# A change to a kernel

A Trainium2 kernel in raw Bass. Each change is traced through the code before it is run; then its result is given, and at the end why.

## The inputs

From the reference program:

~~~python
kernel_name = 'mk_rec_standalone_d1_rec_r8_1f0f46'
_drawn_inputs = setup_inputs
def setup_inputs(seed: int=0):
    np.random.seed(seed)
    _w = jnp.asarray
    def _rec_inputs():
        import jax
        import jax.numpy as jnp
        _rk = jax.random.key(seed)
        r_hist_items = -0.000161372 + 0.999968 * jax.random.normal(jax.random.fold_in(_rk, 1), (512, 200, 128), jnp.float32)
        r_hist_mask = jax.random.bernoulli(jax.random.fold_in(_rk, 2), 0.5013, (512, 200))
        r_hist_age_hours = jax.random.uniform(jax.random.fold_in(_rk, 3), (512, 200), jnp.float32, 0.0, 168)
        r_hist_popularity = jax.random.uniform(jax.random.fold_in(_rk, 4), (512, 200), jnp.float32, 0.0, 0.999999)
        return (r_hist_items, r_hist_mask, r_hist_age_hours, r_hist_popularity)
    r_hist_items, r_hist_mask, r_hist_age_hours, r_hist_popularity = _rec_inputs()
    def _L0_rec_setup():
        import jax, jax.numpy as jnp
        import numpy as np
        B, T, D = (512, 200, 128)
        K_SHORT = 5
        key = jax.random.key(seed)
        ks = jax.random.split(key, 8)
        hist_items = jax.random.normal(ks[0], (B, T, D), dtype=jnp.float32)
        hist_mask = jax.random.randint(ks[1], (B, T), 0, 2).astype(bool)
        hist_mask = hist_mask.at[:, 0].set(True)
        hist_age_hours = jax.random.uniform(ks[2], (B, T), dtype=jnp.float32) * 168.0
        hist_popularity = jax.random.uniform(ks[3], (B, T), dtype=jnp.float32)
        s = 1.0 / float(np.sqrt(D))
        Wq = jax.random.normal(ks[4], (D, D), dtype=jnp.float32) * s
        Wk = jax.random.normal(ks[5], (D, D), dtype=jnp.float32) * s
        Wv = jax.random.normal(ks[6], (D, D), dtype=jnp.float32) * s
        gate_w = jax.random.normal(ks[7], (1, 2), dtype=jnp.float32) * 0.5
        gate_b = jnp.zeros((1,), dtype=jnp.float32)
        ln_gamma = jnp.ones((D,), dtype=jnp.float32)
        ln_beta = jnp.zeros((D,), dtype=jnp.float32)
        decay_alpha = jnp.asarray(0.05, dtype=jnp.float32)
        return {'hist_items': hist_items, 'hist_mask': hist_mask, 'hist_age_hours': hist_age_hours, 'hist_popularity': hist_popularity, 'Wq': Wq, 'Wk': Wk, 'Wv': Wv, 'gate_w': gate_w, 'gate_b': gate_b, 'ln_gamma': ln_gamma, 'ln_beta': ln_beta, 'decay_alpha': decay_alpha}
    _L0_rec_all = _L0_rec_setup()
    _L0_rec_in = {k: v for k, v in _L0_rec_all.items() if k in ('Wq', 'Wk', 'Wv', 'gate_w', 'gate_b', 'ln_gamma', 'ln_beta', 'decay_alpha')}
    del _L0_rec_all
    return {'r_hist_items': r_hist_items, 'r_hist_mask': r_hist_mask, 'r_hist_age_hours': r_hist_age_hours, 'r_hist_popularity': r_hist_popularity, 'L0_rec_Wq': _L0_rec_in['Wq'], 'L0_rec_Wk': _L0_rec_in['Wk'], 'L0_rec_Wv': _L0_rec_in['Wv'], 'L0_rec_gate_w': _L0_rec_in['gate_w'], 'L0_rec_gate_b': _L0_rec_in['gate_b'], 'L0_rec_ln_gamma': _L0_rec_in['ln_gamma'], 'L0_rec_ln_beta': _L0_rec_in['ln_beta'], 'L0_rec_decay_alpha': _L0_rec_in['decay_alpha']}
def setup_inputs(seed=0):
    import zlib
    import numpy as np
    out = dict(_drawn_inputs(seed))
    spreads = {'L0_rec_ln_gamma': (1.0, 0.2), 'L0_rec_ln_beta': (0.0, 0.1)}
    factors = {'r_hist_popularity': 64.0, 'L0_rec_gate_w': 8.0}
    for name, (base, spread) in spreads.items():
        noise = np.random.default_rng([zlib.crc32(name.encode()), seed]).standard_normal(out[name].shape)
        drawn = base * np.exp(spread * noise) if base else spread * noise
        out[name] = jnp.asarray(drawn.astype(out[name].dtype))
    for name, factor in factors.items():
        out[name] = (out[name] * factor).astype(out[name].dtype)
    return out
~~~

## The kernel

This version passes the check below. Parts that the changes do not touch are left out, as marked.

~~~python
import concourse.bass as bass
from concourse import mybir
from concourse.alu_op_type import AluOpType as ALU
from contextlib import ExitStack
F32 = mybir.dt.float32
U8 = mybir.dt.uint8
I32 = mybir.dt.int32
U32 = mybir.dt.uint32
ACT = mybir.ActivationFunctionType
AX = mybir.AxisListType
NUSER, NITEM, D = 512, 200, 128
P = 128
LAST = 5
PU = 8
ROWS = NITEM // PU
TU = P // PU
NTILE = NUSER // TU
PAIR = 2
NPAIR = NTILE // PAIR
GP = 4
NGROUP = NPAIR // GP
SLOTS = GP * PAIR
PROWS = PAIR * ROWS
PUSERS = PAIR * TU
NPROD = (ROWS + 1) // 2
BIG = 3.0e38
SCALE = float(D) ** -0.5
DOTS = 14
VPROD = 4
GPROD = ROWS - DOTS - VPROD
GCHUNKS = ((0, GPROD // 2), (GPROD // 2, GPROD))
POOL_IDENT = 5
POOL_CONSTANTS = 21
def build(nc, items, mask, age, pop, Wq, Wk, Wv, gate_w, gate_b, gamma, beta, decay_alpha, out):
    items_t = items.rearrange("u t d -> (u t d)").rearrange("(g p n) -> g p n", p=P, n=ROWS * D)
    items_rows = items.rearrange("u t d -> (u t) d")
    mask_t = mask.rearrange("u t -> (u t)").rearrange("(g p r) -> p g r", p=P, r=ROWS)
# ... lines 38 to 41 left out
    with ctx:
        def sb(name, shape, dt=F32):
            return ctx.enter_context(nc.sbuf_tensor(name, shape, dt))
        def bank(name):
            return ctx.enter_context(nc.psum_tensor(name, [P, 512], F32))
        def sem(name):
            return ctx.enter_context(nc.semaphore(name))
        x = sb("x", [P, SLOTS, ROWS * D])
        wq, wk, wv = sb("wq", [P, D]), sb("wk", [P, D]), sb("wv", [P, D])
        wqk, wv_t = sb("wqk", [P, D]), sb("wv_t", [P, D])
        ident = sb("ident", [P, P])
        ones = sb("ones", [P, 1])
        own = sb("own", [P, TU])
        fold = sb("fold", [P, 2, PAIR, TU])
        unfold = sb("unfold", [PUSERS, PAIR, 2, 2, TU])
        spread = sb("spread", [P, 2, PAIR, TU, PU])
        gam, bet = sb("gam", [P, D]), sb("bet", [P, D])
        gw, gb, da = sb("gw", [P, 2]), sb("gb", [P, 1]), sb("da", [P, 1])
        mask_p = sb("mask_p", [P, NTILE, ROWS], U8)
# ... lines 61 to 68 left out
        rcnt = sb("rcnt", [PUSERS, NPAIR])
# ... lines 70 to 80 left out
        short = sb("short", [P, D])
        mblk = sb("mblk", [P, 2, PAIR, ROWS, TU])
        pblk = sb("pblk", [P, 2, PAIR, ROWS, TU])
        sums = sb("sums", [P, 2 * D])
        rcnt_rows = sb("rcnt_rows", [P, NPAIR])
        mean_p = sb("mean_p", [P, PAIR * P])
        query = sb("query", [P, 2, PAIR, D])
        vprod = sb("vprod", [P, PAIR, VPROD * D])
# ... lines 89 to 96 left out
        wts = sb("wts", [P, PAIR, ROWS])
        wsum = sb("wsum", [P, GP * PAIR])
        wsum_blk = sb("wsum_blk", [P, GP * PAIR, TU])
        wx = sb("wx", [P, 2 * D])
        rden = sb("rden", [P, 1])
        att, att_t = sb("att", [P, D]), sb("att_t", [P, D])
        user = sb("user", [P, D])
        bn = sb("bn", [P, 6])
        mv = sb("mv", [P, 2])
        vare, half, rstd = sb("vare", [P, 1]), sb("half", [P, 1]), sb("rstd", [P, 1])
        y0, y1 = sb("y0", [P, D]), sb("y1", [P, D])
        y = sb("y", [P, NGROUP, D])
        ps_sum = bank("ps_sum")
        ps_chain = bank("ps_chain")
        ps_max = bank("ps_max")
        ps_wx = bank("ps_wx")
        ps_group = bank("ps_group")
        ps_fin = bank("ps_fin")
        c_mean = ps_chain[:, 256:512]
        c_query = ps_chain[:, 0:PAIR * D]
        x_loaded = [sem(f"x_loaded{i}") for i in range(SLOTS)]
# ... lines 118 to 127 left out
        mblk_ready = sem("mblk_ready")
        sum_done, sum_copied = sem("sum_done"), sem("sum_copied")
        rcnt_ready, rcnt_spread, rcnt_rows_ready = sem("rcnt_ready"), sem("rcnt_spread"), sem("rcnt_rows_ready")
        mean_done, mean_copied = sem("mean_done"), sem("mean_copied")
# ... lines 132 to 137 left out
        exp_done, wts_ready, pblk_ready = sem("exp_done"), sem("wts_ready"), sem("pblk_ready")
        wx_done, wx_copied, wx_folded = sem("wx_done"), sem("wx_copied"), sem("wx_folded")
        wsum_ready, den_done, rden_ready, att_ready = (
            sem("wsum_ready"), sem("den_done"), sem("rden_ready"), sem("att_ready"))
# ... lines 142 to 148 left out
        def steps(eng, step, last_step, first=0):
            for k in range(first, GP):
                step(0, k)
            with eng.Fori(1, NGROUP) as g:
                for k in range(GP):
                    step(g, k)
            for s in range(NPAIR, last_step + 1):
                step(s // GP, s % GP)
        def has(s, back, n=NPAIR):
            return not isinstance(s, int) or 0 <= s - back < n
        def rows(i, a, b):
            return x[:, i, a * D:b * D].rearrange("p (r d) -> p r d", d=D)
        @block.sync
        def _(sp):
            def store(q):
                sp.wait_ge(y_ready, q + 1)
                sp.dma_start(out[bass.ds(q * P, P), :], y[:, bass.ds(q, 1), :].rearrange("p q d -> p (q d)")
                             ).then_inc(y_stored, 16)
            def step(g, k):
                s = g * GP + k
                if has(s, GP):
                    sp.wait_ge(wx_done, s - GP + 1)
                for t in range(PAIR):
                    i = k * PAIR + t
                    sp.dma_start(x[:, i, :], items_t[bass.ds(s * PAIR + t, 1), :, :].rearrange("g p n -> (g p) n")
                                 ).then_inc(x_loaded[i], 16)
            sp.dma_start(mask_p[:, :, :], mask_t).then_inc(ld_mask_p, 16)
            sp.dma_start(mask_s[:, :, :], mask_pairs).then_inc(ld_mask_s, 16)
            for dst, src in ((wq, Wq), (wk, Wk), (wv, Wv)):
                sp.dma_start(dst[:, :], src).then_inc(ld_weights, 16)
            sp.dma_start(mask_u[:, :, :], mask_n).then_inc(ld_mask_u, 16)
            sp.dma_start(gw[:, :], gate_w.broadcast_to([P, 2])).then_inc(ld_small, 16)
            for dst, src in ((da, decay_alpha), (gb, gate_b), (gam, gamma), (bet, beta)):
                sp.dma_start(dst[:, :], src.unsqueeze(0).broadcast_to([P, src.shape[0]])).then_inc(ld_small, 16)
            sp.dma_start(pop_u[:, :, :], pop_n).then_inc(ld_users, 16)
            sp.dma_start(age_u[:, :, :], age_n).then_inc(ld_users, 16)
            step(0, 0)
            sp.dma_start(age_p[:, :].rearrange("p (g r) -> p g r", r=ROWS), age_t).then_inc(ld_age_p, 16)
            steps(sp, step, NPAIR - 1, first=1)
            for q in range(NGROUP):
                store(q)
            sp.wait_ge(y_stored, 16 * NGROUP)
        @block.gpsimd
        def _(pool):
            made = [0]
            def link(ins):
                made[0] += 1
                ins.then_inc(pool_setup, 1)
                pool.wait_ge(pool_setup, made[0])
            def select(ap, op, pattern, base, mult, fill):
                link(nc.gpsimd.affine_select(out=ap, in_=ap, compare_op=op, fill=fill, base=base,
                                             pattern=pattern, channel_multiplier=mult))
            def build_mblk(s, k):
                if has(s, 2):
                    pool.wait_ge(sum_done, s - 1)
                for t in range(PAIR):
                    m = mask_f[:, bass.ds(s * PAIR + t, 1), :].rearrange("p g r -> p (g r)")
                    nc.gpsimd.tensor_tensor(mblk[:, k % 2, t, :, :], own[:, :].unsqueeze(1).broadcast_to([P, ROWS, TU]),
                                            m.unsqueeze(2).broadcast_to([P, ROWS, TU]), ALU.mult).then_inc(mblk_ready, 1)
            def build_pblk(s, k):
                pool.wait_ge(wts_ready, s * PAIR + PAIR)
                if has(s, 2):
                    pool.wait_ge(wx_done, s - 1)
                for t in range(PAIR):
                    nc.gpsimd.tensor_tensor(pblk[:, k % 2, t, :, :], own[:, :].unsqueeze(1).broadcast_to([P, ROWS, TU]),
                                            wts[:, t, :].unsqueeze(2).broadcast_to([P, ROWS, TU]), ALU.mult
                                            ).then_inc(pblk_ready, 1)
            def products(s, k, t):
                pool.wait_ge(query_ready, s + 1)
                if has(s, 1):
                    pool.wait_ge(gsums_done, (s - 1) * PAIR + t + 1)
                r0 = DOTS + VPROD
                for a, b in GCHUNKS:
                    nc.gpsimd.tensor_tensor(gprod[:, t, a * D:b * D].rearrange("p (r d) -> p r d", d=D),
                                            rows((k % GP) * PAIR + t, r0 + a, r0 + b),
                                            query[:, k % 2, t, :].unsqueeze(1).broadcast_to([P, b - a, D]),
                                            ALU.mult).then_inc(gprod_ready, 1)
            def inverse_deviation(q):
                pool.wait_ge(var_ready, q + 1)
                nc.gpsimd.tensor_tensor(rstd[:, :], vare[:, :], half[:, :], ALU.pow).then_inc(rstd_ready, 1)
            link(nc.gpsimd.memset(own[:, :], 1.0))
            select(own[:, :], ALU.is_ge, [[-PU, TU]], 0, 1, 0.0)
            select(own[:, :], ALU.is_ge, [[PU, TU]], PU - 1, -1, 0.0)
            link(nc.gpsimd.memset(ident[:, :], 0.0))
            select(ident[:, :], ALU.not_equal, [[-1, P]], 0, 1, 1.0)
            pool.wait_ge(mask_ready, 1)
            build_mblk(0, 0)
            link(nc.gpsimd.memset(fold[:, :, :, :].rearrange("p a t u -> p (a t u)"), 0.0))
            for rr in range(2):
                for h in range(2):
                    select(fold[:, rr, :, :], ALU.not_equal, [[-64, PAIR], [-1, TU]], -(32 * h + TU * rr), 1, 1.0)
            link(nc.gpsimd.memset(unfold[:, :, :, :, :].rearrange("q t h r u -> q (t h r u)"), 0.0))
            for h in range(2):
                for rr in range(2):
                    select(unfold[:, :, h, rr, :], ALU.not_equal, [[-TU, PAIR], [-1, TU]], 0, 1, 1.0)
            for rr in range(2):
                link(nc.gpsimd.tensor_copy(spread[:, rr, :, :, :].rearrange("p t u c -> p (t u) c"),
                                           fold[:, rr, :, :].rearrange("p t u -> p (t u)").unsqueeze(2)
                                           .broadcast_to([P, PUSERS, PU])))
            link(nc.gpsimd.iota(pos[:, :], [[1, NITEM]], base=0, channel_multiplier=0,
                                allow_small_or_imprecise_dtypes=True))
            link(nc.gpsimd.iota(user0[:, :], [[NITEM * P, NGROUP]], base=0, channel_multiplier=NITEM,
                                allow_small_or_imprecise_dtypes=True))
            link(nc.gpsimd.memset(ones[:, :], 1.0))
            link(nc.gpsimd.memset(half[:, :], -0.5))
            def gather(g, k):
                if k == 1:
                    if has(g, 1):
                        pool.wait_ge(short_part, g * LAST)
                    nc.gpsimd.tensor_copy(group_row[:, :], first_row[:, bass.ds(g, 1)]).then_inc(row_copied, 1)
                    pool.wait_ge(row_copied, g + 1)
                    pool.sem_inc(pool_passed, 1)
                for i in range(LAST)[2 * k - 2:2 * k]:
# ... lines 262 to 265 left out
            def step(g, k):
                s = g * GP + k
                if has(s, 0) and has(s, 1):
                    build_mblk(s, k)
                if k > 0 and has(s, 0):
                    gather(g, k)
                if has(s, 1):
                    for t in range(PAIR):
                        products(s - 1, k - 1, t)
                if has(s, 2):
                    build_pblk(s - 2, k)
                if k == 3 and has(g, 1, NGROUP):
                    inverse_deviation(g - 1)
            pool.wait_ge(rows_ready, 1)
            steps(pool, step, NPAIR + 3)
            assert made[0] == POOL_CONSTANTS
        @block.tensor
        def _(pe):
            def sum_rows(bank_, blk, i0, k, ms):
                for m0 in ms:
                    for t in range(PAIR):
                        for m in (m0, m0 + 1):
                            if m >= NPROD:
                                continue
                            n = min(2, ROWS - 2 * m)
                            c = 32 * (2 * t + m % 2)
                            w = blk[:, k % 2, t, 2 * m:2 * m + n, :].rearrange("p r u -> p (r u)")
                            ins = nc.tensor.matmul(bank_[c:c + n * TU, 0:n * D], w,
                                                   x[:, i0 + t, 2 * m * D:(2 * m + n) * D],
                                                   start=(m < 2), stop=(m >= NPROD - 2))
                return ins
            def mean_rows(src):
                for rr in range(2):
                    ins = nc.tensor.matmul(c_mean, src[:, rr * D:(rr + 1) * D],
                                           spread[:, rr, :, :, :].rearrange("p t u c -> p (t u c)"),
                                           start=(rr == 0), stop=(rr == 1))
                return ins
            def fold_rows(dst, src):
                for rr in range(2):
                    ins = nc.tensor.matmul(dst, fold[:, rr, :, :].rearrange("p t u -> p (t u)"),
                                           src[:, rr * D:(rr + 1) * D], start=(rr == 0), stop=(rr == 1))
                return ins
            M0 = list(range(0, NPROD, 2))
            def step(g, k):
                s = g * GP + k
                i_new, i_old = k * PAIR, ((k - 2) % GP) * PAIR
                if has(s, 0):
                    for t in range(PAIR):
                        pe.wait_ge(x_loaded[i_new + t], g * 16 + 16)
                    pe.wait_ge(mblk_ready, s * PAIR + PAIR)
                    if has(s, 1):
                        pe.wait_ge(sum_copied, s)
                    sum_rows(ps_sum, mblk, i_new, k, M0[:2])
                if has(s, 2):
                    pe.wait_ge(pmax_ready, s - 1)
                    if has(s, 3):
                        pe.wait_ge(exp_done, s - 2)
                    nc.tensor.transpose(ps_max[0:PAIR, 0:P], pmax[:, :], ident[:, :]).then_inc(pmax_turned, 1)
                if has(s, 0):
                    sum_rows(ps_sum, mblk, i_new, k, M0[2:4])
                if has(s, 2):
                    pe.wait_ge(nmax_ready, s - 1)
                    pe.sem_inc(pe_passed, 1)
                    nc.tensor.transpose(ps_max[:, P:P + PAIR], nmax[:, :], ident[0:PAIR, 0:PAIR]).then_inc(nmax_turned, 1)
                if k == 3 and has(g, 1, NGROUP):
                    pe.wait_ge(att_t_ready, g)
                    nc.tensor.matmul(ps_fin[:, 256:384], att_t[:, :], wv_t[:, :], start=True, stop=True
                                     ).then_inc(long_done, 1)
                if has(s, 0):
                    sum_rows(ps_sum, mblk, i_new, k, M0[4:]).then_inc(sum_done, 1)
                if has(s, 3):
                    pe.wait_ge(wx_copied, s - 2)
                    if k == 3 and has(g, 1):
                        pe.wait_ge(att_ready, g)
                    c = 32 * ((k - 3) % GP)
                    fold_rows(ps_group[c:c + PUSERS, 0:D], wx).then_inc(wx_folded, 1)
                if k == 2 and has(g, 1, NGROUP):
                    pe.wait_ge(wsum_ready, g)
                    nc.tensor.matmul(ps_fin[:, 0:1], wsum_blk[:, :, :].rearrange("p t u -> p (t u)"), ones[:, :],
                                     start=True, stop=True).then_inc(den_done, 1)
                if has(s, 0):
                    pe.wait_ge(sum_copied, s + 1)
                    if has(s, 1):
                        pe.wait_ge(query_ready, s)
                    mean_rows(sums).then_inc(mean_done, 1)
                if has(s, 2):
                    pe.wait_ge(pblk_ready, (s - 2) * PAIR + PAIR)
                    if has(s, 3):
                        pe.wait_ge(wx_copied, s - 2)
                    sum_rows(ps_wx, pblk, i_old, k, M0[:3])
                if has(s, 0):
                    pe.wait_ge(mean_copied, s + 1)
                    for t in range(PAIR):
                        ins = nc.tensor.matmul(c_query[:, t * D:(t + 1) * D], mean_p[:, t * P:(t + 1) * P], wqk[:, :],
                                               start=True, stop=True)
                    ins.then_inc(query_done, 1)
                if has(s, 2):
                    sum_rows(ps_wx, pblk, i_old, k, M0[3:]).then_inc(wx_done, 1)
                if k == 2 and has(g, 1, NGROUP):
                    pe.wait_ge(att_ready, g)
                    nc.tensor.transpose(ps_fin[:, 128:256], att[:, :], ident[:, :]).then_inc(att_turned, 1)
            pe.wait_ge(ld_weights, 48)
            pe.wait_ge(pool_setup, POOL_IDENT)
            nc.tensor.matmul(ps_fin[:, 0:D], wq[:, :], wk[:, :], start=True, stop=True)
            nc.tensor.transpose(ps_fin[:, 128:256], wv[:, :], ident[:, :]).then_inc(wqk_done, 1)
            pe.wait_ge(pool_setup, POOL_CONSTANTS)
            pe.wait_ge(wqk_ready, 2)
            pe.wait_ge(rcnt_ready, 1)
            nc.tensor.matmul(ps_fin[:, 0:NPAIR], unfold[:, :, :, :, :].rearrange("q t h r u -> q (t h r u)"), rcnt[:, :],
                             start=True, stop=True).then_inc(rcnt_spread, 1)
            steps(pe, step, NPAIR + 3)
        @block.scalar
        def _(act):
            def sum_products(s, k, t, which, a, b):
                prod, r0, n = (vprod, DOTS, VPROD) if which == "v" else (gprod, DOTS + VPROD, GPROD)
                if which == "v" and a == 0:
                    act.wait_ge(vprod_ready, s * PAIR + t + 1)
                    if has(s, 2):
                        act.wait_ge(kept_ready, s - 1)
                if which == "g":
                    act.wait_ge(gprod_ready, (s * PAIR + t) * len(GCHUNKS) + (1 if b <= GCHUNKS[0][1] else 2))
                for r in range(a, b):
                    src = prod[:, t, r * D:(r + 1) * D]
                    ins = nc.scalar.activation(src, src, ACT.Copy, accum_out=score[:, k % 2, t, r0 + r:r0 + r + 1])
                if b == n:
                    ins.then_inc(vsums_done if which == "v" else gsums_done, 1)
            def step(g, k):
                s = g * GP + k
                if has(s, 1):
                    sum_products(s - 1, k - 1, 0, "v", 0, VPROD)
                if has(s, 3):
                    act.wait_ge(wx_done, s - 2)
                    if has(s, 4):
                        act.wait_ge(wx_folded, s - 3)
                    nc.scalar.activation(wx[:, :], ps_wx[:, 0:2 * D], ACT.Copy).then_inc(wx_copied, 1)
                if has(s, 2):
                    act.wait_ge(nmax_turned, s - 1)
                    nc.scalar.activation(nmax_p[:, :], ps_max[:, P:P + PAIR], ACT.Copy).then_inc(nmax_copied, 1)
                    act.wait_ge(nmax_copied, s - 1)
                    for t in range(PAIR):
                        ins = nc.scalar.activation(ex[:, t, :], kept[:, t * ROWS:(t + 1) * ROWS], ACT.Exp,
                                                   bias=nmax_p[:, t:t + 1])
                    ins.then_inc(exp_done, 1)
                if has(s, 1):
                    sum_products(s - 1, k - 1, 1, "v", 0, VPROD)
                if has(s, 0):
                    act.wait_ge(sum_done, s + 1)
                    if has(s, 1):
                        act.wait_ge(mean_done, s)
                    nc.scalar.activation(sums[:, :], ps_sum[:, 0:2 * D], ACT.Copy, scale=rcnt_rows[:, bass.ds(s, 1)]
                                         ).then_inc(sum_copied, 1)
                if has(s, 1):
                    sum_products(s - 1, k - 1, 0, "g", 0, GCHUNKS[0][1])
                    sum_products(s - 1, k - 1, 0, "g", GCHUNKS[0][1], GPROD)
                if has(s, 0):
                    act.wait_ge(mean_done, s + 1)
                    nc.scalar.activation(mean_p[:, :], c_mean, ACT.Copy).then_inc(mean_copied, 1)
                if has(s, 1):
                    sum_products(s - 1, k - 1, 1, "g", 0, GCHUNKS[0][1])
                if has(s, 0):
                    act.wait_ge(query_done, s + 1)
                    if has(s, 2):
                        act.wait_ge(dots_done, (s - 1) * PAIR)
                        act.wait_ge(gprod_ready, (s - 1) * PAIR * len(GCHUNKS))
                    nc.scalar.activation(query[:, k % 2, :, :].rearrange("p t d -> p (t d)"), c_query, ACT.Copy
                                         ).then_inc(query_ready, 1)
                if has(s, 1):
                    sum_products(s - 1, k - 1, 1, "g", GCHUNKS[0][1], GPROD)
            act.wait_ge(sp_exp_in, 1)
            nc.scalar.activation(soft[:, 1:2], soft[:, 0:1], ACT.Exp).then_inc(sp_exp, 1)
            act.wait_ge(sp_ln_in, 1)
            nc.scalar.activation(soft[:, 3:4], soft[:, 2:3], ACT.Ln).then_inc(sp_ln, 1)
            act.wait_ge(rcnt_spread, 1)
            nc.scalar.activation(rcnt_rows[:, :], ps_fin[:, 0:NPAIR], ACT.Copy).then_inc(rcnt_rows_ready, 1)
            act.wait_ge(rcnt_rows_ready, 1)
            act.wait_ge(gate_in, 1)
            nc.scalar.activation(st[:, 12:14, :], st[:, 10:12, :], ACT.Exp).then_inc(gate_exp, 1)
            step(0, 0)
            act.wait_ge(alpha_ready, 1)
            act.wait_ge(ld_age_p, 16)
            nc.scalar.activation(decay[:, :], age_p[:, :], ACT.Exp, scale=soft[:, 5:6]).then_inc(decay_exp, 1)
            steps(act, step, NPAIR + 2, first=1)
        @block.vector
        def _(dve):
            made = [0]
            def link(ins):
                made[0] += 1
                ins.then_inc(dve_setup, 1)
                dve.wait_ge(dve_setup, made[0])
            V = nc.vector
            CNT, LOW, FIRST, DEN, RDEN, SPOP, SAGE, T0, T1, Z, ZNEG, ZABS, EZNEG, EZABS, GATE, GDIV = (
                st[:, n, :] for n in range(16))
            def setup_early():
# ... lines 459 to 462 left out
                link(V.tensor_scalar(rcnt[:, :], rcnt[:, :], 1e-6, None, ALU.add))
                V.reciprocal(rcnt[:, :], rcnt[:, :]).then_inc(rcnt_ready, 1)
                dve.wait_ge(ld_mask_u, 16)
                link(V.tensor_reduce(CNT, mask_u[:, :, :], AX.X, ALU.add))
                link(V.tensor_scalar(CNT, CNT, 1.0, None, ALU.max))
                link(V.tensor_scalar(LOW, CNT, -float(LAST), None, ALU.add))
                link(V.tensor_scalar(FIRST, LOW, 0.0, None, ALU.max))
                dve.wait_ge(pool_setup, POOL_CONSTANTS)
                V.tensor_tensor(first_row[:, :], FIRST, user0[:, :], ALU.add).then_inc(rows_ready, 1)
                dve.wait_ge(wqk_done, 1)
                V.tensor_scalar(wqk[:, :], ps_fin[:, 0:D], SCALE, None, ALU.mult).then_inc(wqk_ready, 1)
                V.tensor_copy(wv_t[:, :], ps_fin[:, 128:256]).then_inc(wqk_ready, 1)
            def setup_decay():
                dve.wait_ge(ld_small, 80)
                V.scalar_tensor_tensor(out=soft[:, 0:1], in0=da[:, :], scalar=-1.0, in1=da[:, :],
                                       op0=ALU.mult, op1=ALU.min).then_inc(sp_exp_in, 1)
                dve.wait_ge(sp_exp, 1)
                V.tensor_scalar(soft[:, 2:3], soft[:, 1:2], 1.0, None, ALU.add).then_inc(sp_ln_in, 1)
# ... lines 481 to 484 left out
            def setup_masked_decay():
                dve.wait_ge(mask_ready, 1)
                mp = mask_f[:, :, :].rearrange("p g r -> p (g r)")
                link(V.tensor_scalar(hide[:, :], mp, -1.0, BIG, ALU.add, ALU.mult))
                dve.wait_ge(decay_exp, 1)
                link(V.scalar_tensor_tensor(out=decay[:, :], in0=decay[:, :], scalar=1e-12, in1=mp,
                                            op0=ALU.add, op1=ALU.mult))
# ... lines 492 to 519 left out
            def short_term(g, i):
# ... lines 521 to 524 left out
                else:
                    dve.wait_ge(short_part, g * LAST + i)
                    ins = V.scalar_tensor_tensor(out=short[:, :], in0=taken[:, i, :], scalar=w, in1=short[:, :],
                                                 op0=ALU.mult, op1=ALU.add)
                ins.then_inc(short_part, 1)
            def mask_and_max(s, k):
                dve.wait_ge(vsums_done, s * PAIR + PAIR)
                dve.wait_ge(gsums_done, s * PAIR + PAIR)
                dve.wait_ge(dots_done, s * PAIR + PAIR)
                V.tensor_tensor(kept[:, :], score[:, k % 2, :, :].rearrange("p t r -> p (t r)"),
                                hide[:, bass.ds(s * PROWS, PROWS)], ALU.add).then_inc(kept_ready, 1)
                dve.wait_ge(kept_ready, s + 1)
                V.tensor_reduce(pmax[:, :], kept[:, :].rearrange("p (t r) -> p t r", t=PAIR), AX.X, ALU.max
                                ).then_inc(pmax_ready, 1)
            def user_max(s):
                dve.wait_ge(pmax_turned, s + 1)
                V.tensor_reduce(umax[:, :], ps_max[0:PAIR, 0:P].rearrange("t (u c) -> t u c", c=PU), AX.X, ALU.max
                                ).then_inc(umax_ready, 1)
                dve.wait_ge(umax_ready, s + 1)
                V.tensor_scalar(nmax[:, :].rearrange("t (u c) -> t u c", c=PU),
                                umax[:, :].unsqueeze(2).broadcast_to([PAIR, TU, PU]), -1.0, None, ALU.mult
                                ).then_inc(nmax_ready, 1)
            def weights(s, k):
                dve.wait_ge(exp_done, s + 1)
                if has(s, 1):
                    dve.wait_ge(pblk_ready, s * PAIR)
                for t in range(PAIR):
                    i = (k % GP) * PAIR + t
                    V.scalar_tensor_tensor(out=wts[:, t, :], in0=ex[:, t, :], scalar=1.0,
                                           in1=decay[:, bass.ds(s * PROWS + t * ROWS, ROWS)],
                                           op0=ALU.mult, op1=ALU.mult, accum_out=wsum[:, i:i + 1]).then_inc(wts_ready, 1)
            def products(s, k, t):
                dve.wait_ge(query_ready, s + 1)
                if has(s, 1):
                    dve.wait_ge(vsums_done, (s - 1) * PAIR + t + 1)
                V.tensor_tensor(vprod[:, t, :].rearrange("p (r d) -> p r d", d=D),
                                rows((k % GP) * PAIR + t, DOTS, DOTS + VPROD),
                                query[:, k % 2, t, :].unsqueeze(1).broadcast_to([P, VPROD, D]),
                                ALU.mult).then_inc(vprod_ready, 1)
            def dots(s, k, t, a, b):
                for r in range(a, b):
                    ins = V.scalar_tensor_tensor(out=junk_v[:, t, r, :], in0=x[:, (k % GP) * PAIR + t, r * D:(r + 1) * D],
                                                 scalar=1.0, in1=query[:, k % 2, t, :], op0=ALU.mult, op1=ALU.mult,
                                                 accum_out=score[:, k % 2, t, r:r + 1])
                if a < b == DOTS:
                    ins.then_inc(dots_done, 1)
            def finish_att(g):
                dve.wait_ge(den_done, g)
                V.reciprocal(rden[:, :], ps_fin[:, 0:1]).then_inc(rden_ready, 1)
                dve.wait_ge(rden_ready, g)
                dve.wait_ge(wx_folded, g * GP)
                V.tensor_scalar(att[:, :], ps_group[:, 0:D], rden[:, :], None, ALU.mult).then_inc(att_ready, 1)
            def finish_user(g):
                dve.wait_ge(long_done, g)
                dve.wait_ge(short_part, g * LAST)
                V.scalar_tensor_tensor(out=user[:, :], in0=ps_fin[:, 256:384], scalar=stay_[:, bass.ds(g - 1, 1)],
                                       in1=short[:, :], op0=ALU.mult, op1=ALU.add).then_inc(user_ready, 1)
            def finish_stats(g):
                dve.wait_ge(user_ready, g)
                V.bn_stats(bn[:, :], user[:, :]).then_inc(bn_ready, 1)
            def finish_moments(g):
                dve.wait_ge(bn_ready, g)
                dve.sem_inc(dve_passed, 1)
                V.bn_aggr(mv[:, :], bn[:, :]).then_inc(mv_ready, 1)
            def finish_variance(g):
                dve.wait_ge(mv_ready, g)
                V.tensor_scalar(vare[:, :], mv[:, 1:2], 1e-5, None, ALU.add).then_inc(var_ready, 1)
            def finish_centre(g):
                dve.wait_ge(rstd_ready, g)
                V.tensor_scalar(y0[:, :], user[:, :], mv[:, 0:1], rstd[:, :], ALU.subtract, ALU.mult
                                ).then_inc(norm_ready, 1)
            def finish_scale(g):
                dve.wait_ge(norm_ready, g)
                V.tensor_tensor(y1[:, :], y0[:, :], gam[:, :], ALU.mult).then_inc(scaled_ready, 1)
            def finish_shift(g):
                dve.wait_ge(scaled_ready, g)
                V.tensor_tensor(y[:, bass.ds(g - 1, 1), :].rearrange("p q d -> p (q d)"), y1[:, :], bet[:, :], ALU.add
                                ).then_inc(y_ready, 1)
            def step(g, k):
                s = g * GP + k
                fin = has(g, 1, NGROUP)
                if has(s, 1):
                    products(s - 1, k - 1, 0)
                    products(s - 1, k - 1, 1)
                if has(s, 2):
                    mask_and_max(s - 2, k)
                if k == 3 and fin:
                    dve.wait_ge(att_turned, g)
                    V.tensor_copy(att_t[:, :], ps_fin[:, 128:256]).then_inc(att_t_ready, 1)
                if has(s, 1):
                    dots(s - 1, k - 1, 0, 0, 3)
                if has(s, 2):
                    user_max(s - 2)
                if has(s, 1):
                    dots(s - 1, k - 1, 0, 3, 10)
                if has(s, 2):
                    weights(s - 2, k - 2)
                if k == 1 and fin:
                    dve.wait_ge(wts_ready, (s - 1) * PAIR)
                    V.tensor_tensor(wsum_blk[:, :, :], own[:, :].unsqueeze(1).broadcast_to([P, GP * PAIR, TU]),
                                    wsum[:, :].unsqueeze(2).broadcast_to([P, GP * PAIR, TU]), ALU.mult
                                    ).then_inc(wsum_ready, 1)
                if k == 0 and fin:
                    for i in range(LAST):
                        short_term(g - 1, i)
                        if has(s, 1):
                            dots(s - 1, k - 1, 0, 10 + i, min(11 + i, DOTS))
                elif k == 2 and fin:
                    finish_att(g)
                    dots(s - 1, k - 1, 0, 10, DOTS) if has(s, 1) else None
                elif k == 3 and fin:
                    for i, part in enumerate((finish_user, finish_stats, finish_moments, finish_variance)):
                        part(g)
                        if has(s, 1):
                            dots(s - 1, k - 1, 0, 10 + i, min(11 + i, DOTS))
                elif has(s, 1):
                    dots(s - 1, k - 1, 0, 10, DOTS)
                if k == 3 and fin:
                    if has(s, 1):
                        dots(s - 1, k - 1, 1, 0, DOTS - 6)
                    for i, part in enumerate((finish_centre, finish_scale, finish_shift)):
                        part(g)
                        if has(s, 1):
                            dots(s - 1, k - 1, 1, DOTS - 6 + 2 * i, DOTS - 4 + 2 * i)
                elif has(s, 1):
                    dots(s - 1, k - 1, 1, 0, DOTS)
# ... lines 651 to 657 left out
def kernel(**inputs):
# ... lines 659 to 665 left out
    for name in names:
        a = _np.ascontiguousarray(inputs[name])
        arrays[f"in_{name}_dram"] = a
        args.append(nc.dram_tensor(f"in_{name}_dram", a.shape, mybir.dt.from_np(a.dtype), kind="ExternalInput").ap())
    out = nc.dram_tensor("out_dram", (NUSER, D), F32, kind="ExternalOutput").ap()
# ... lines 671 to 674 left out
~~~

## The check

Each version is built for the chip and then run in the instruction-level simulator with its race detector on. The run must end, and the outputs must be finite and agree with the reference within bounds. A version can fail by a data race, a semaphore race, a deadlock, NaN or inf, wrong values, a read of memory that it has not written, or a refusal by the build. The simulator fills memory that was never written with NaN and refuses most reads of bytes that still belong to an earlier tile. The race detector takes semaphore waits and drains, with what follows from them, as order. Queue order serves between TensorE's matmuls and transposes, except in the row-tile case below; on another engine it does not order a compute instruction's write after an earlier compute instruction's read, whatever the distance. It also counts as data races, when nothing orders them, two engines on one PSUM bank and 32-partition quadrant, reads included; two matmuls from different row tiles of one tiling mode into one bank and quadrant; and two Pool instructions in which different Q7 cores both read or both write the same 16 partitions, the cores being counted from each operand's start partition. A wait on an engine's compute instruction covers its earlier compute instructions. Most reads of SBUF or PSUM bytes last written under another tensor's name are refused, padding included.

## Change 1, to the kernel above

~~~diff
--- before.py
+++ after.py
@@ -21,6 +21,7 @@
 NGROUP = NPAIR // GP
 SLOTS = GP * PAIR
 PROWS = PAIR * ROWS
+CG = 4
 PUSERS = PAIR * TU
 NPROD = (ROWS + 1) // 2
 BIG = 3.0e38
@@ -30,7 +31,7 @@
 GPROD = ROWS - DOTS - VPROD
 GCHUNKS = ((0, GPROD // 2), (GPROD // 2, GPROD))
 POOL_IDENT = 5
-POOL_CONSTANTS = 21
+POOL_CONSTANTS = 18
 def build(nc, items, mask, age, pop, Wq, Wk, Wv, gate_w, gate_b, gamma, beta, decay_alpha, out):
     items_t = items.rearrange("u t d -> (u t d)").rearrange("(g p n) -> g p n", p=P, n=ROWS * D)
     items_rows = items.rearrange("u t d -> (u t) d")
@@ -52,9 +53,9 @@
         ident = sb("ident", [P, P])
         ones = sb("ones", [P, 1])
         own = sb("own", [P, TU])
-        fold = sb("fold", [P, 2, PAIR, TU])
-        unfold = sb("unfold", [PUSERS, PAIR, 2, 2, TU])
-        spread = sb("spread", [P, 2, PAIR, TU, PU])
+        fold = sb("fold", [P, 2, 3, TU])
+        unfold = sb("unfold", [PUSERS, PAIR, CG * 2, TU])
+        spread = sb("spread", [P, 2, TU, PU])
         gam, bet = sb("gam", [P, D]), sb("bet", [P, D])
         gw, gb, da = sb("gw", [P, 2]), sb("gb", [P, 1]), sb("da", [P, 1])
         mask_p = sb("mask_p", [P, NTILE, ROWS], U8)
@@ -81,8 +82,8 @@
         short = sb("short", [P, D])
         mblk = sb("mblk", [P, 2, PAIR, ROWS, TU])
         pblk = sb("pblk", [P, 2, PAIR, ROWS, TU])
-        sums = sb("sums", [P, 2 * D])
-        rcnt_rows = sb("rcnt_rows", [P, NPAIR])
+        sums = sb("sums", [P, PAIR, 2 * D])
+        rcnt_rows = sb("rcnt_rows", [P, NPAIR, PAIR])
         mean_p = sb("mean_p", [P, PAIR * P])
         query = sb("query", [P, 2, PAIR, D])
         vprod = sb("vprod", [P, PAIR, VPROD * D])
@@ -97,7 +98,7 @@
         wts = sb("wts", [P, PAIR, ROWS])
         wsum = sb("wsum", [P, GP * PAIR])
         wsum_blk = sb("wsum_blk", [P, GP * PAIR, TU])
-        wx = sb("wx", [P, 2 * D])
+        wx = sb("wx", [P, PAIR, 2 * D])
         rden = sb("rden", [P, 1])
         att, att_t = sb("att", [P, D]), sb("att_t", [P, D])
         user = sb("user", [P, D])
@@ -166,9 +167,9 @@
                              ).then_inc(y_stored, 16)
             def step(g, k):
                 s = g * GP + k
-                if has(s, GP):
-                    sp.wait_ge(wx_done, s - GP + 1)
                 for t in range(PAIR):
+                    if has(s, GP):
+                        sp.wait_ge(wx_done, (s - GP) * PAIR + t + 1)
                     i = k * PAIR + t
                     sp.dma_start(x[:, i, :], items_t[bass.ds(s * PAIR + t, 1), :, :].rearrange("g p n -> (g p) n")
                                  ).then_inc(x_loaded[i], 16)
@@ -199,17 +200,17 @@
                 link(nc.gpsimd.affine_select(out=ap, in_=ap, compare_op=op, fill=fill, base=base,
                                              pattern=pattern, channel_multiplier=mult))
             def build_mblk(s, k):
-                if has(s, 2):
-                    pool.wait_ge(sum_done, s - 1)
                 for t in range(PAIR):
+                    if has(s, 2):
+                        pool.wait_ge(sum_done, (s - 2) * PAIR + t + 1)
                     m = mask_f[:, bass.ds(s * PAIR + t, 1), :].rearrange("p g r -> p (g r)")
                     nc.gpsimd.tensor_tensor(mblk[:, k % 2, t, :, :], own[:, :].unsqueeze(1).broadcast_to([P, ROWS, TU]),
                                             m.unsqueeze(2).broadcast_to([P, ROWS, TU]), ALU.mult).then_inc(mblk_ready, 1)
             def build_pblk(s, k):
-                pool.wait_ge(wts_ready, s * PAIR + PAIR)
-                if has(s, 2):
-                    pool.wait_ge(wx_done, s - 1)
                 for t in range(PAIR):
+                    pool.wait_ge(wts_ready, s * PAIR + t + 1)
+                    if has(s, 2):
+                        pool.wait_ge(wx_done, (s - 2) * PAIR + t + 1)
                     nc.gpsimd.tensor_tensor(pblk[:, k % 2, t, :, :], own[:, :].unsqueeze(1).broadcast_to([P, ROWS, TU]),
                                             wts[:, t, :].unsqueeze(2).broadcast_to([P, ROWS, TU]), ALU.mult
                                             ).then_inc(pblk_ready, 1)
@@ -234,17 +235,14 @@
             pool.wait_ge(mask_ready, 1)
             build_mblk(0, 0)
             link(nc.gpsimd.memset(fold[:, :, :, :].rearrange("p a t u -> p (a t u)"), 0.0))
+            for c in range(CG):
+                select(fold[:, :, 1, :], ALU.not_equal, [[-TU, 2], [-1, TU]], -32 * c, 1, 1.0)
+            for t in range(PAIR):
+                link(nc.gpsimd.tensor_copy(unfold[:, t, :, :], ident[0:PUSERS, t * TU:(t + 1) * TU].unsqueeze(1)
+                                           .broadcast_to([PUSERS, CG * 2, TU])))
             for rr in range(2):
-                for h in range(2):
-                    select(fold[:, rr, :, :], ALU.not_equal, [[-64, PAIR], [-1, TU]], -(32 * h + TU * rr), 1, 1.0)
-            link(nc.gpsimd.memset(unfold[:, :, :, :, :].rearrange("q t h r u -> q (t h r u)"), 0.0))
-            for h in range(2):
-                for rr in range(2):
-                    select(unfold[:, :, h, rr, :], ALU.not_equal, [[-TU, PAIR], [-1, TU]], 0, 1, 1.0)
-            for rr in range(2):
-                link(nc.gpsimd.tensor_copy(spread[:, rr, :, :, :].rearrange("p t u c -> p (t u) c"),
-                                           fold[:, rr, :, :].rearrange("p t u -> p (t u)").unsqueeze(2)
-                                           .broadcast_to([P, PUSERS, PU])))
+                link(nc.gpsimd.tensor_copy(spread[:, rr, :, :], fold[:, rr, 1, :].unsqueeze(2)
+                                           .broadcast_to([P, TU, PU])))
             link(nc.gpsimd.iota(pos[:, :], [[1, NITEM]], base=0, channel_multiplier=0,
                                 allow_small_or_imprecise_dtypes=True))
             link(nc.gpsimd.iota(user0[:, :], [[NITEM * P, NGROUP]], base=0, channel_multiplier=NITEM,
@@ -281,48 +279,57 @@
             assert made[0] == POOL_CONSTANTS
         @block.tensor
         def _(pe):
-            def sum_rows(bank_, blk, i0, k, ms):
-                for m0 in ms:
-                    for t in range(PAIR):
-                        for m in (m0, m0 + 1):
-                            if m >= NPROD:
-                                continue
-                            n = min(2, ROWS - 2 * m)
-                            c = 32 * (2 * t + m % 2)
-                            w = blk[:, k % 2, t, 2 * m:2 * m + n, :].rearrange("p r u -> p (r u)")
-                            ins = nc.tensor.matmul(bank_[c:c + n * TU, 0:n * D], w,
-                                                   x[:, i0 + t, 2 * m * D:(2 * m + n) * D],
-                                                   start=(m < 2), stop=(m >= NPROD - 2))
+            def sum_rows(bank_, blk, i, k, t):
+                for m in range(NPROD):
+                    n = min(2, ROWS - 2 * m)
+                    c = 32 * (m % CG)
+                    ins = nc.tensor.matmul(bank_[c:c + n * TU, t * 2 * D:t * 2 * D + n * D],
+                                           blk[:, k % 2, t, 2 * m:2 * m + n, :].rearrange("p r u -> p (r u)"),
+                                           x[:, i + t, 2 * m * D:(2 * m + n) * D],
+                                           start=(m < CG), stop=(m >= NPROD - CG))
                 return ins
-            def mean_rows(src):
+            def mean_rows(src, t):
                 for rr in range(2):
-                    ins = nc.tensor.matmul(c_mean, src[:, rr * D:(rr + 1) * D],
-                                           spread[:, rr, :, :, :].rearrange("p t u c -> p (t u c)"),
+                    ins = nc.tensor.matmul(c_mean[:, t * P:(t + 1) * P], src[:, t, rr * D:(rr + 1) * D],
+                                           spread[:, rr, :, :].rearrange("p u c -> p (u c)"),
                                            start=(rr == 0), stop=(rr == 1))
                 return ins
             def fold_rows(dst, src):
-                for rr in range(2):
-                    ins = nc.tensor.matmul(dst, fold[:, rr, :, :].rearrange("p t u -> p (t u)"),
-                                           src[:, rr * D:(rr + 1) * D], start=(rr == 0), stop=(rr == 1))
+                for t in range(PAIR):
+                    for rr in range(2):
+                        ins = nc.tensor.matmul(dst, fold[:, rr, 1 - t:3 - t, :].rearrange("p t u -> p (t u)"),
+                                               src[:, t, rr * D:(rr + 1) * D], start=(t + rr == 0), stop=(t + rr == 2))
                 return ins
-            M0 = list(range(0, NPROD, 2))
+            def masked_sums(s, g, k, t):
+                pe.wait_ge(x_loaded[k * PAIR + t], g * 16 + 16)
+                pe.wait_ge(mblk_ready, s * PAIR + t + 1)
+                if has(s, 1):
+                    pe.wait_ge(sum_copied, (s - 1) * PAIR + t + 1)
+                sum_rows(ps_sum, mblk, k * PAIR, k, t).then_inc(sum_done, 1)
+            def weighted_sums(s, k, t):
+                pe.wait_ge(pblk_ready, s * PAIR + t + 1)
+                if has(s, 1):
+                    pe.wait_ge(wx_copied, (s - 1) * PAIR + t + 1)
+                sum_rows(ps_wx, pblk, (k % GP) * PAIR, k, t).then_inc(wx_done, 1)
             def step(g, k):
                 s = g * GP + k
-                i_new, i_old = k * PAIR, ((k - 2) % GP) * PAIR
                 if has(s, 0):
-                    for t in range(PAIR):
-                        pe.wait_ge(x_loaded[i_new + t], g * 16 + 16)
-                    pe.wait_ge(mblk_ready, s * PAIR + PAIR)
-                    if has(s, 1):
-                        pe.wait_ge(sum_copied, s)
-                    sum_rows(ps_sum, mblk, i_new, k, M0[:2])
+                    masked_sums(s, g, k, 0)
                 if has(s, 2):
                     pe.wait_ge(pmax_ready, s - 1)
                     if has(s, 3):
                         pe.wait_ge(exp_done, s - 2)
                     nc.tensor.transpose(ps_max[0:PAIR, 0:P], pmax[:, :], ident[:, :]).then_inc(pmax_turned, 1)
-                if has(s, 0):
-                    sum_rows(ps_sum, mblk, i_new, k, M0[2:4])
+                if has(s, 3):
+                    pe.wait_ge(wx_copied, (s - 2) * PAIR)
+                    if k == 3 and has(g, 1):
+                        pe.wait_ge(att_ready, g)
+                    c = 32 * ((k - 3) % GP)
+                    fold_rows(ps_group[c:c + PUSERS, 0:D], wx).then_inc(wx_folded, 1)
+                if k == 2 and has(g, 1, NGROUP):
+                    pe.wait_ge(wsum_ready, g)
+                    nc.tensor.matmul(ps_fin[:, 0:1], wsum_blk[:, :, :].rearrange("p t u -> p (t u)"), ones[:, :],
+                                     start=True, stop=True).then_inc(den_done, 1)
                 if has(s, 2):
                     pe.wait_ge(nmax_ready, s - 1)
                     pe.sem_inc(pe_passed, 1)
@@ -332,27 +339,15 @@
                     nc.tensor.matmul(ps_fin[:, 256:384], att_t[:, :], wv_t[:, :], start=True, stop=True
                                      ).then_inc(long_done, 1)
                 if has(s, 0):
-                    sum_rows(ps_sum, mblk, i_new, k, M0[4:]).then_inc(sum_done, 1)
-                if has(s, 3):
-                    pe.wait_ge(wx_copied, s - 2)
-                    if k == 3 and has(g, 1):
-                        pe.wait_ge(att_ready, g)
-                    c = 32 * ((k - 3) % GP)
-                    fold_rows(ps_group[c:c + PUSERS, 0:D], wx).then_inc(wx_folded, 1)
-                if k == 2 and has(g, 1, NGROUP):
-                    pe.wait_ge(wsum_ready, g)
-                    nc.tensor.matmul(ps_fin[:, 0:1], wsum_blk[:, :, :].rearrange("p t u -> p (t u)"), ones[:, :],
-                                     start=True, stop=True).then_inc(den_done, 1)
-                if has(s, 0):
-                    pe.wait_ge(sum_copied, s + 1)
+                    masked_sums(s, g, k, 1)
                     if has(s, 1):
                         pe.wait_ge(query_ready, s)
-                    mean_rows(sums).then_inc(mean_done, 1)
-                if has(s, 2):
-                    pe.wait_ge(pblk_ready, (s - 2) * PAIR + PAIR)
-                    if has(s, 3):
-                        pe.wait_ge(wx_copied, s - 2)
-                    sum_rows(ps_wx, pblk, i_old, k, M0[:3])
+                    for t in range(PAIR):
+                        pe.wait_ge(sum_copied, s * PAIR + t + 1)
+                        ins = mean_rows(sums, t)
+                    ins.then_inc(mean_done, 1)
+                if has(s, 2):
+                    weighted_sums(s - 2, k - 2, 0)
                 if has(s, 0):
                     pe.wait_ge(mean_copied, s + 1)
                     for t in range(PAIR):
@@ -360,7 +355,7 @@
                                                start=True, stop=True)
                     ins.then_inc(query_done, 1)
                 if has(s, 2):
-                    sum_rows(ps_wx, pblk, i_old, k, M0[3:]).then_inc(wx_done, 1)
+                    weighted_sums(s - 2, k - 2, 1)
                 if k == 2 and has(g, 1, NGROUP):
                     pe.wait_ge(att_ready, g)
                     nc.tensor.transpose(ps_fin[:, 128:256], att[:, :], ident[:, :]).then_inc(att_turned, 1)
@@ -371,8 +366,11 @@
             pe.wait_ge(pool_setup, POOL_CONSTANTS)
             pe.wait_ge(wqk_ready, 2)
             pe.wait_ge(rcnt_ready, 1)
-            nc.tensor.matmul(ps_fin[:, 0:NPAIR], unfold[:, :, :, :, :].rearrange("q t h r u -> q (t h r u)"), rcnt[:, :],
-                             start=True, stop=True).then_inc(rcnt_spread, 1)
+            for t in range(PAIR):
+                ins = nc.tensor.matmul(ps_fin[:, t * NPAIR:(t + 1) * NPAIR],
+                                       unfold[:, t, :, :].rearrange("q c u -> q (c u)"), rcnt[:, :],
+                                       start=True, stop=True)
+            ins.then_inc(rcnt_spread, 1)
             steps(pe, step, NPAIR + 3)
         @block.scalar
         def _(act):
@@ -394,10 +392,12 @@
                 if has(s, 1):
                     sum_products(s - 1, k - 1, 0, "v", 0, VPROD)
                 if has(s, 3):
-                    act.wait_ge(wx_done, s - 2)
                     if has(s, 4):
                         act.wait_ge(wx_folded, s - 3)
-                    nc.scalar.activation(wx[:, :], ps_wx[:, 0:2 * D], ACT.Copy).then_inc(wx_copied, 1)
+                    for t in range(PAIR):
+                        act.wait_ge(wx_done, (s - 3) * PAIR + t + 1)
+                        nc.scalar.activation(wx[:, t, :], ps_wx[:, t * 2 * D:(t + 1) * 2 * D], ACT.Copy
+                                             ).then_inc(wx_copied, 1)
                 if has(s, 2):
                     act.wait_ge(nmax_turned, s - 1)
                     nc.scalar.activation(nmax_p[:, :], ps_max[:, P:P + PAIR], ACT.Copy).then_inc(nmax_copied, 1)
@@ -409,11 +409,12 @@
                 if has(s, 1):
                     sum_products(s - 1, k - 1, 1, "v", 0, VPROD)
                 if has(s, 0):
-                    act.wait_ge(sum_done, s + 1)
                     if has(s, 1):
                         act.wait_ge(mean_done, s)
-                    nc.scalar.activation(sums[:, :], ps_sum[:, 0:2 * D], ACT.Copy, scale=rcnt_rows[:, bass.ds(s, 1)]
-                                         ).then_inc(sum_copied, 1)
+                    for t in range(PAIR):
+                        act.wait_ge(sum_done, s * PAIR + t + 1)
+                        nc.scalar.activation(sums[:, t, :], ps_sum[:, t * 2 * D:(t + 1) * 2 * D], ACT.Copy,
+                                             scale=rcnt_rows[:, bass.ds(s, 1), t]).then_inc(sum_copied, 1)
                 if has(s, 1):
                     sum_products(s - 1, k - 1, 0, "g", 0, GCHUNKS[0][1])
                     sum_products(s - 1, k - 1, 0, "g", GCHUNKS[0][1], GPROD)
@@ -436,7 +437,8 @@
             act.wait_ge(sp_ln_in, 1)
             nc.scalar.activation(soft[:, 3:4], soft[:, 2:3], ACT.Ln).then_inc(sp_ln, 1)
             act.wait_ge(rcnt_spread, 1)
-            nc.scalar.activation(rcnt_rows[:, :], ps_fin[:, 0:NPAIR], ACT.Copy).then_inc(rcnt_rows_ready, 1)
+            nc.scalar.activation(rcnt_rows[:, :, :], ps_fin[:, 0:NTILE].rearrange("p (t s) -> p s t", t=PAIR), ACT.Copy
+                                 ).then_inc(rcnt_rows_ready, 1)
             act.wait_ge(rcnt_rows_ready, 1)
             act.wait_ge(gate_in, 1)
             nc.scalar.activation(st[:, 12:14, :], st[:, 10:12, :], ACT.Exp).then_inc(gate_exp, 1)
~~~

### Trace

1. Hunks in diff order.
   - Constants: `CG = 4`, and `POOL_CONSTANTS` goes from 21 to 18.
   - Shapes: `fold` [P,2,3,TU], `unfold` [32,2,8,16], `spread` [P,2,16,8], `sums` and `wx` [P,2,256], `rcnt_rows` [P,16,2].
   - SP: the slot reload waits on `wx_done` per tile.
   - Pool: `build_mblk` and `build_pblk` wait per tile, and the constants are built differently.
   - PE: `sum_rows` now does one tile over four column positions, at columns `t*2*D` of `ps_sum` or `ps_wx`. `mean_rows` and `fold_rows` are rewritten, and new helpers `masked_sums` and `weighted_sums` increment once per tile. The fold and the den matmul move ahead of the `nmax` transpose.
   - PE setup: two matmuls into `ps_fin[:, 0:32]`.
   - ACT: the `wx` and `sums` copies are split per tile, and `rcnt_rows` is copied from a rearranged view of `ps_fin`.

2. Pool count. `own` takes 1 + 2 = 3 and `ident` 1 + 1 = 5, which matches `POOL_IDENT`. The `fold` memset makes 6, four selects 10, two `unfold` copies 12, two `spread` copies 14, two iotas 16, and the `ones` and `half` memsets 18. The assert holds.

3. Constant values.
   - The select over `fold[:, :, 1, :]` puts 1.0 where p = 32c + 16rr + u. Middle indices 0 and 2 stay zero from the memset.
   - `fold[:, rr, 1 - t:3 - t, :]` gives (own, 0) for t=0 and (0, own) for t=1. `start` is only at t+rr=0 and `stop` only at 2, so one group of four matmuls gives 32 output rows.
   - `unfold[q,t,*,u]` is `ident[q, 16t+u]`, repeated 8 times over 16 users = 128 columns. It matches the partition order 32(m%4) + 16(r%2) + u.
   - Each Pool instruction that builds a constant is linked by a wait, so the constants are ordered among themselves.

4. `rcnt_rows`. The matmuls fill `ps_fin` columns 0:16 (t=0) and 16:32 (t=1). `"p (t s) -> p s t"` over 0:32 gives [P,16,2]. `rcnt_rows[:, bass.ds(s, 1), t]` is [P,1], a legal scale. The earlier readers of `ps_fin` are covered by `pe.wait_ge(wqk_ready, 2)`, and ACT reads after `rcnt_spread`, which is incremented by the second matmul. MATMULs complete in order, so both are done.

5. `sum_rows` by hand, with NPROD = 13. m = 0..3 start quadrants 0, 32, 64, 96. m = 4..11 accumulate. m = 12 has n = 1 and writes 16 partitions at c=0. `start` clears bits over the whole bank × quadrant, not data. With t=1 at columns 256:512, its start clears t=0's bits. Tile 0's group has already issued in full, and its data remains. Numerically this is correct. Each quadrant receives full-K, 128-row matmuls, so there is a single row tile.

6. Can ACT's read of tile 0 meet PE's writes of tile 1? PE at s=0: `masked_sums(s, g, k, 0)` writes `ps_sum[:, 0:256]` over all four quadrants, and its last matmul brings `sum_done` to 1. No `has(s,2)` or `has(s,3)` block runs, so `masked_sums(s, g, k, 1)` is next. It waits `x_loaded[1]` ≥ 16 (SP's DMA) and `mblk_ready` ≥ 2 (Pool). `has(0, 1)` is false, so it does not wait on `sum_copied`. Then it writes `ps_sum[:, 256:512]`.

7. ACT at s=0: `act.wait_ge(sum_done, s * PAIR + t + 1)` is a wait for 1, then it reads `ps_sum[:, 0:256]`. That wait covers tile 0 only. The columns are disjoint, but `bank` makes `ps_sum` a [P,512] fp32 tensor, 2 KiB per partition, exactly one bank, and both accesses span quadrants 0 to 3. The Trainium skill on PSUM says a TensorE write and a ScalarE read in one bank × quadrant collide even at disjoint columns, and that guarding must be by bank and quadrant. The check counts exactly this as a data race.

8. Is there an indirect order? PE waits for `sum_copied` ≥ 1 only before `mean_rows(sums, 0)`, after tile 1's matmuls have been issued. ACT waits for `sum_done` = 2 only for its second copy. Pool's `mblk_ready` = 2 comes from `build_mblk(0, 0)`, which waits on nothing from ACT. The order is open both ways.

9. Middle trip, s=5 (g=1, k=1). Tile 1 waits `sum_copied` ≥ (5−1)·2+1+1 = 10, which is pair 4's second copy. Tile 0's copy of pair 5 is count 11, so it is not covered. Between the two calls PE waits on `wx_copied` ≥ 6, `nmax_ready` ≥ 4 and the like. ACT does its `wx` copies before the `sums` copy in its step, so no such wait includes count 11. At s=15 the values are 30 needed against 31, the same gap. The old code had one `sum_done` at the end of both tiles, so its copy never met these writes.

10. `ps_wx`. Pair p tile 0 gives `wx_done` 2p+1, tile 1 gives 2p+2. ACT in step p+3 waits 2p+1 and reads columns 0:256. PE's tile 1 matmuls run in step p+2 behind `mean_copied` ≥ p+3, which ACT gives in its step p+2, before that read. PE's tile 1 also waits `pblk_ready` from Pool. Nothing puts those matmuls before the tile 0 read, so this is a second gap of the same kind. The next pair's tile 0 write is closed: the fold waited `wx_copied` ≥ (s−2)·2, both copies.

11. Other waits.
    - `sums` overwrite: `mean_done` ≥ s covers both tiles.
    - `wx` overwrite: `wx_folded` ≥ s−3.
    - SP reload of slot i: tile t of pair s−4 is done by `wx_done` 2(s−4)+t+1. `sum_done` and the dots precede it through the `pblk` and `wts` chain.
    - Deadlock in the moved fold: at step s it needs ACT's `wx` copy of step s, which needs `vprod_ready` from DVE after `query_ready` s, given by the previous PE step. No cycle.
    - den at k=2 needs `wsum_ready` from DVE's k=1. `finish_att` needs `wx_folded` 4g, and step 4g+2 gives 4g folds. It closes.

12. SBUF growth: `sums` and `wx` +1 KiB each, `unfold` +512 B, `fold` +128 B, `rcnt_rows` +64 B, `spread` −1 KiB, about 1.7 KiB net. The total cannot be formed with declarations left out.

13. Weighing. Numbers, counts, shapes and progress all hold. The per-tile split puts both tiles into one bank and lets ACT read one while PE writes the other. At s=0 this pair is unordered on every schedule and comes first, with `ps_wx` following at the third step. The forecast is a data race on PSUM bank `ps_sum`.

Verdict before the run: it fails with a data race (chance of passing: 4 in 100).

### Result

The version failed with a data race.

~~~text
PsumBankConflict: PSUM bank conflict (core 0): Activation READ(ps_sum) and the earlier PE WRITE(ps_sum) both use PSUM bank 0, partitions 0-31, and nothing orders them: the earlier instruction is PE instruction #30 and engine Activation is only synchronized with PE instructions through #17.
Prior Instruction I-580 :  PE Matmult out=[dt.float32@ps_sum_set+256:[[512, 16], [1, 128]]] in=[dt.float32@x_set+6272:[[25600, 128], [1, 128]], dt.float32@mblk_set+784:[[1600, 128], [1, 16]]] start_tensor_calc=False stop_tensor_calc=True tile_size=(128, 32) tile_position=(0, 0)  update:S[sum_done]++1
Current Instruction I-1303 : ACT Activation wait:S[sum_done]>=1 out=[dt.float32@sums_set:[[512, 128], [1, 256]]] in=[dt.float32@ps_sum_set:[[512, 128], [1, 256]], 0, dt.float32@rcnt_rows_set:[[32, 128], [2, 1]], 0] func=ActivationFunctionType.Copy  update:S[sum_copied]++1
~~~

## Trying a fix

Steps 6 to 8 found it: I-1303 waits for `sum_done` 1 and reads `ps_sum`, while I-580, PE #30, writes from column 256; ACT knows PE through #17. Step 10 names the same gap on `ps_wx`. Each tile needs its own bank, which keeps the split.

~~~diff
--- before.py
+++ after.py
@@ -108,8 +108,8 @@
         y0, y1 = sb("y0", [P, D]), sb("y1", [P, D])
         y = sb("y", [P, NGROUP, D])
-        ps_sum = bank("ps_sum")
+        ps_sum = [bank(f"ps_sum{t}") for t in range(PAIR)]
         ps_chain = bank("ps_chain")
         ps_max = bank("ps_max")
-        ps_wx = bank("ps_wx")
+        ps_wx = [bank(f"ps_wx{t}") for t in range(PAIR)]
         ps_group = bank("ps_group")
         ps_fin = bank("ps_fin")
@@ -284,5 +284,5 @@
                     n = min(2, ROWS - 2 * m)
                     c = 32 * (m % CG)
-                    ins = nc.tensor.matmul(bank_[c:c + n * TU, t * 2 * D:t * 2 * D + n * D],
+                    ins = nc.tensor.matmul(bank_[t][c:c + n * TU, 0:n * D],
                                            blk[:, k % 2, t, 2 * m:2 * m + n, :].rearrange("p r u -> p (r u)"),
                                            x[:, i + t, 2 * m * D:(2 * m + n) * D],
@@ -397,5 +397,5 @@
                     for t in range(PAIR):
                         act.wait_ge(wx_done, (s - 3) * PAIR + t + 1)
-                        nc.scalar.activation(wx[:, t, :], ps_wx[:, t * 2 * D:(t + 1) * 2 * D], ACT.Copy
+                        nc.scalar.activation(wx[:, t, :], ps_wx[t][:, 0:2 * D], ACT.Copy
                                              ).then_inc(wx_copied, 1)
                 if has(s, 2):
@@ -414,5 +414,5 @@
                     for t in range(PAIR):
                         act.wait_ge(sum_done, s * PAIR + t + 1)
-                        nc.scalar.activation(sums[:, t, :], ps_sum[:, t * 2 * D:(t + 1) * 2 * D], ACT.Copy,
+                        nc.scalar.activation(sums[:, t, :], ps_sum[t][:, 0:2 * D], ACT.Copy,
                                              scale=rcnt_rows[:, bass.ds(s, 1), t]).then_inc(sum_copied, 1)
                 if has(s, 1):
~~~

Bank t is now written only by tile t; the waits on `sum_copied` and `wx_copied` at count (s-1)*2+t+1 order that write after the previous copy, and `sum_done` and `wx_done` order each copy after its matmuls. The printed banks rise from six to eight, which exactly fills PSUM, so another allocation in a left-out line would break the build. A second race in the moved fold is the other risk; its waits on `wx_copied` and `att_ready` appear sufficient. Chance of passing: 88 in 100.

The patched version passed the check.

The pass confirms that ACT's copy of tile 0 and PE's matmuls of tile 1 no longer share a bank; it was run in the simulator, not on a chip. The patch cures the fault for `ps_sum` and `ps_wx`, adds no wait and gives up only two spare banks. The `ps_wx` part was not tested alone. The pass also shows that the left-out lines do not overfill PSUM.

## Why change 1 failed

The message and the Trainium skill on PSUM give the rule: a TensorE write and a ScalarE read in one bank and quadrant collide, disjoint columns included. Before the change, the single `sum_done` after both tiles protected the copy, and `wx_done` did the same for `ps_wx`. A chip could be harmed too, if the accesses overlap in time: by that page an overlap raises `PSUM_COLLISION` and colliding reads return wrong data (not run).

The trace in hindsight. The forecast was right, and steps 6 to 8 decided it. Step 11 is loose where it says that the previous PE step gives `query_ready`: ACT raises it, after PE's `query_done` of that step, and the conclusion of no cycle stands. The recounts hold: 18 Pool links, 13 matmuls per tile, 10 needed against 11 at s=5, 30 against 31 at s=15, and 1728 bytes of growth. Step 8 does not name `mask_ready`, for which Pool waits before `build_mblk(0, 0)` and whose increment is in left-out lines; the message, by which nothing orders the pair, bears the step out. The second fault, on `ps_wx` in step 10, was not reported by the failing run; the patched version does not have it, because it uses `ps_wx[t]`. The pass also settles the doubts over constants, `fold_rows`, SBUF space and progress as far as the build and the simulator go.

To carry over. When one completion count over a PSUM bank is split into a count per part, check that the early reader and the later TensorE writes use different banks or quadrants, or that a wait orders them; disjoint columns of one bank do not separate them.
